# A change to a kernel

A Trainium2 kernel in raw Bass. Each change is traced through the code before it is run; then its result is given, and at the end why.

## The inputs

From the reference program:

~~~python
kernel_name = 'mk_prb_d2_jaxref_r8_6b1a92'
~~~

The reference program's inputs, by name, type and shape:

~~~text
L0_attn_hidden_states: float32 [2, 1024, 256]
L0_attn_W_qkvz: float32 [256, 12288]
L0_attn_W_ba: float32 [256, 64]
L0_attn_conv_w: float32 [8192, 4]
L0_attn_dt_bias: float32 [32]
L0_attn_A_log: float32 [32]
L0_attn_norm_w: float32 [128]
L0_attn_W_out: float32 [4096, 256]
L0_ffn_W_r: float32 [8, 256]
L0_ffn_b_r: float32 [8]
L0_ffn_W1: float32 [1024, 256]
L0_ffn_b1: float32 [1024]
L0_ffn_W2: float32 [256, 1024]
L0_ffn_b2: float32 [256]
L0_ffn_A1: float32 [8, 8, 256]
L0_ffn_B1: float32 [8, 1024, 8]
L0_ffn_A2: float32 [8, 8, 1024]
L0_ffn_B2: float32 [8, 256, 8]
L1_attn_Wq: float32 [16, 256]
L1_attn_Wk: float32 [16, 256]
L1_attn_Wog: float32 [256, 256]
L1_attn_Wig: float32 [256, 256]
L1_attn_Wo: float32 [256, 256]
L1_attn_g_norm_w: float32 [256]
L1_ffn_w_gate: float32 [256, 1024]
L1_ffn_w_up: float32 [256, 1024]
L1_ffn_w_down: float32 [1024, 256]
~~~

## The kernel

This version passes the check below. Parts that the changes do not touch are left out, as marked.

~~~python
from contextlib import ExitStack, contextmanager
import concourse.bass as bass
from concourse import mybir
F32 = mybir.dt.float32
U32 = mybir.dt.uint32
ALU = mybir.AluOpType
ACT = mybir.ActivationFunctionType
AX = mybir.AxisListType
P = 128
B, T, D = 2, 1024, 256
KT = D // P
C = T // P
NT = B * C
HK, HV, DK = 16, 32, 128
U = 4
STEPS = HK * C
PAIRS = STEPS // 2
# ... lines 18 to 20 left out
UNIT = P * (P + 1)
LN_EPS = 1e-5
class Step:
    def __init__(self, i, off):
        self.i, self.off = i, off
        self.live = i is not None or 0 <= off < STEPS
        self.c = off % C
    def count(self, own, per):
        return own if self.i is None else per * self.i + own
    def at(self, scale=1, add=0):
        return self.count(scale * self.off + add, scale * SLOTS)
    def done(self, back=0):
        return self.at(1, 1 - back)
    def pairs(self, scale=1, add=0):
        return self.count(scale * (self.off // 2) + add, scale * SLOTS // 2)
    def head(self, scale=1, add=0):
        return self.count(scale * (self.off // C) + add, scale * SLOTS // C)
class Slot:
# ... lines 39 to 42 left out
    def off(self, lag):
        return self.k - lag
@contextmanager
def phase_semaphores(nc):
    held = []
    def new(name):
        held.append(nc.alloc_semaphore(name))
# ... lines 50 to 53 left out
def masks(nc, ctx):
    sb = lambda n, s, d=F32: ctx.enter_context(nc.sbuf_tensor(n, s, d))
# ... lines 56 to 61 left out
    made = ctx.enter_context(nc.semaphore("masks_made"))
    m["made"] = made
    with nc.Block() as block:
        @block.gpsimd
        def _(pool):
# ... lines 67 to 71 left out
                               base=0, pattern=[[-1, P]], channel_multiplier=1)
            pool.affine_select(out=m["le"][:], in_=m["le"][:], compare_op=ALU.is_ge, fill=0.0,
                               base=0, pattern=[[1, P]], channel_multiplier=-1)
            pool.affine_select(out=m["gt"][:], in_=m["gt"][:], compare_op=ALU.is_ge, fill=0.0,
# ... lines 76 to 93 stand in the diff
        ykq = [sb(f"ykq{r}", [P, 2, B, 256]) for r in range(4)]
        yv = sb("yv", [P, 2, B, 256])
        gs = [sb(f"gs{r}", [P, NKIND, U]) for r in range(8)]
        ty = [sb(f"ty{r}", [P, 10, 4]) for r in range(8)]
# ... lines 98 to 118 left out
        S = sb("S", [P, U, P])
# ... lines 120 to 128 left out
        bank = [ctx.enter_context(nc.psum_tensor(f"bank{i}", [P, 512], F32)) for i in range(8)]
        bU = [b[:].rearrange("p (u n) -> p u n", u=U) for b in bank]
        bB = [b[:].rearrange("p (b n) -> p b n", b=B) for b in bank]
        bH = [b[:, 0:256].rearrange("p (u n) -> p u n", u=U) for b in bank]
        bG = [b[:, 256:512].rearrange("p (u n) -> p u n", u=U) for b in bank]
        nd = nc.dram_tensor("blk_n", (2 * U * UNIT,), F32, kind="Internal").ap()
        td = nc.dram_tensor("blk_t", (2 * U * UNIT,), F32, kind="Internal").ap()
        wd = nc.dram_tensor("blk_w", (2 * U * UNIT,), F32, kind="Internal").ap()
        def units(d, first, n):
            return bass.AP(tensor=d.tensor, offset=first * UNIT, ap=[[P, P], [UNIT, n], [1, P]])
        def diagonal(d, a):
# ... lines 140 to 147 stand in the diff
                            "up_mm", "au_mm", "g_tp", "out_mm"))
        (x16_mm, w1_mm, w2_mm, w3_mm, x64_mm, w64_mm) = (ev(n) for n in (
            "x16_mm", "w1_mm", "w2_mm", "w3_mm", "x64_mm", "w64_mm"))
        (xs_rdy, w1_rdy, w2_rdy, w3_rdy, t64_rdy, xs64_rdy, w64_rdy) = (ev(n) for n in (
            "xs_rdy", "w1_rdy", "w2_rdy", "w3_rdy", "t64_rdy", "xs64_rdy", "w64_rdy"))
        (tanh_rdy, zt_rdy, oq_rdy, ssq_rdy, exp_rdy, kd_rdy, vb_rdy, ssg_rdy, araw_rdy, braw_rdy, gT_rdy, gatn_rdy) = (
            ev(n) for n in ("tanh_rdy", "zt_rdy", "oq_rdy", "ssq_rdy", "exp_rdy", "kd_rdy", "vb_rdy", "ssg_rdy",
                            "araw_rdy", "braw_rdy", "gT_rdy", "gatn_rdy"))
        (acc_rdy, R_rdy, zz_rdy, y_rdy, Us_rdy, N_rdy, S_rdy, o_rdy, gat_rdy, attn_rdy) = (ev(n) for n in (
            "acc_rdy", "R_rdy", "zz_rdy", "y_rdy", "Us_rdy", "N_rdy", "S_rdy", "o_rdy", "gat_rdy", "attn_rdy"))
        tap_a = {k: ev(f"tap{k}a_rdy") for k in (2, 1, 0)}
        tap_b = {k: ev(f"tap{k}b_rdy") for k in (2, 1, 0)}
        (gs_rdy, gtri_rdy, ET_rdy, halo_rdy, sse_rdy, nrm_rdy, nn_rdy, der_rdy, o1_rdy, o2_rdy, o3_rdy, sc_rdy) = (
            ev(n) for n in ("gs_rdy", "gtri_rdy", "ET_rdy", "halo_rdy", "sse_rdy", "nrm_rdy", "nn_rdy", "der_rdy",
                            "o1_rdy", "o2_rdy", "o3_rdy", "sc_rdy"))
# ... lines 163 to 168 stand in the diff
        ROWS = 14
        def pipeline(eng, body):
            for n in range(SLOTS):
                body(Slot(None, n))
            with nc.Fori(1, STEPS // SLOTS, engines=[eng.engine], hint_back_edge=True) as i:
                for k in range(SLOTS):
                    body(Slot(i, k))
            for n in range(STEPS, STEPS + 10):
                body(Slot(None, n))
        def ends(eng, s, sem, t, back=0):
            if s.i is None:
                wait(eng, sem, min(t.done(back), STEPS))
# ... lines 181 to 187 left out
        def last_chunk(s, back):
            return s.off(back) - (STEPS - C) if s.i is None and s.off(back) >= STEPS - C else None
# ... lines 190 to 193 left out
        with nc.Block() as block:
            @block.sync
            def _(sp):
                wq = ins["L0_attn_W_qkvz"].rearrange("(k p) (h c) -> p k h c", p=P, h=HK)
                wo = ins["L0_attn_W_out"].rearrange("(h p) n -> p h n", p=P)
                cw = ins["L0_attn_conv_w"].rearrange("(n p) k -> p n k", p=P)
                sp.dma_start(nw[:], ins["L0_attn_norm_w"].rearrange("(p a) -> p a", a=1)).then_inc(nw_in, 16)
                sp.wait_ge(setup, 1)
                sp.dma_start(units(td, 0, 2 * U), conv[0][:].rearrange("p j b n -> p (j b) n").rearrange(
                    "p a (c n) -> p (a c) n", n=P)).then_inc(tz_in, 16)
                sp.dma_start(units(wd, 0, 2 * U), conv[0][:].rearrange("p j b n -> p (j b) n").rearrange(
                    "p a (c n) -> p (a c) n", n=P)).then_inc(tz_in, 16)
                def weights(s):
# ... lines 207 to 213 stand in the diff
                        h = bass.ds(t.head(), 1)
                        sp.dma_start(wkq[:, :, 0:P], wq[:, :, h, P:2 * P]).then_inc(wkq_in, 16)
# ... lines 216 to 222 stand in the diff
                        h = bass.ds(t.head(), 1)
                        sp.dma_start(wv[:], wq[:, :, h, 2 * P:4 * P]).then_inc(wv_in, 16)
                        sp.dma_start(cv[:], cw[:, bass.ds(t.head(2, 2 * HK), 2), :]).then_inc(wv_in, 16)
                    if t.c == 5:
# ... lines 227 to 229 left out
                        sp.dma_start(wz[:], wq[:, :, bass.ds(t.head(), 1), 4 * P:6 * P]).then_inc(wz_in, 16)
                    if t.c == 7:
# ... lines 232 to 234 left out
                        sp.dma_start(wout[:], wo[:, bass.ds(t.head(2), 2), :]).then_inc(wo_in, 16)
                def base_out(s):
                    t = s.back(4)
                    if not t.live or t.c % 2:
                        return
                    rows, made, before, sent, solved = (held(sp, v) for v in (
                        t.pairs(ROWS, ROWS), t.pairs(1, 1), t.pairs(32), t.pairs(16, 16), t.at(1, -2)))
                    r = t.c // 2 % 2
                    sp.wait_ge(m["made"], 2)
                    wait(sp, row_rdy, rows)
                    wait(sp, t_in, before)
                    sp.wait_ge(tz_in, 32)
                    sp.dma_start(blocks(td), Tb[:]).then_inc(t_out, 16)
                    sp.wait_ge(m["made"], 2)
                    wait(sp, base_rdy, made)
                    wait(sp, w_in, before)
                    sp.dma_start(blocks(wd), Wb[:]).then_inc(w_out, 16)
                    sp.wait_ge(m["made"], 2)
                    wait(sp, t_out, sent)
                    wait(sp, u_mm, solved)
                    for a in range(2):
                        sp.dma_start(Tp[r][64 * a:64 * a + 64].rearrange("p c u n -> p (c u) n"),
                                     diagonal(td, a)).then_inc(t_in, 16)
                    sp.wait_ge(m["made"], 2)
                    wait(sp, w_out, sent)
                    for a in range(2):
                        sp.dma_start(Wp[r][64 * a:64 * a + 64].rearrange("p c u n -> p (c u) n"),
                                     diagonal(wd, a)).then_inc(w_in, 16)
                def dump(s):
# ... lines 264 to 268 left out
                    wait(sp, N_rdy, made)
                    wait(sp, blk_in, read)
                    sp.dma_start(units(nd, U * (t.c % 2), U), N[t.c % RING][:]).then_inc(n_out, 16)
                    if t.c % 2:
                        sp.wait_ge(m["made"], 2)
                        wait(sp, n_out, sent)
                        wait(sp, base_rdy, free)
                        sp.dma_start(Bk[:], blocks(nd)).then_inc(blk_in, 16)
                def body(s):
                    weights(s)
                    base_out(s)
                    dump(s)
                pipeline(sp, body)
                sp.wait_ge(t_in, 32 * PAIRS)
                sp.wait_ge(w_in, 32 * PAIRS)
            @block.gpsimd
            def _(pool):
                pool.memset(conv[0][:], 0.0).then_inc(setup, 1)
                pool.memset(S[:], 0.0)
                pool.memset(Wf[:], 0.0)
                pool.memset(mhalf[:], -0.5)
                pool.memset(mkX[:], -1.0)
                pool.wait_ge(m["made"], 2)
                for u in range(U):
                    last = pool.tensor_copy(le4[:, u, :], m["le"][:])
                last.then_inc(setup, 1)
                pool.wait_ge(setup, 2)
                pool.affine_select(out=mkX[:], in_=mkX[:], compare_op=ALU.is_ge, fill=0.0, base=-16,
                                   pattern=[[-16, 8], [0, 16]], channel_multiplier=1).then_inc(setup, 1)
                pool.wait_ge(setup, 3)
                pool.affine_select(out=mkX[:], in_=mkX[:], compare_op=ALU.is_ge, fill=0.0, base=63,
                                   pattern=[[64, 2], [0, 64]], channel_multiplier=-1).then_inc(setup, 1)
                gflat = gates[:].rearrange("p t k u -> p (t k u)")
# ... lines 302 to 367 left out
                def base_start(t):
                    read, sent = held(pool, t.pairs(16, 16)), held(pool, t.pairs(16))
                    pool.wait_ge(m["made"], 2)
                    pool.wait_ge(blk_in, read)
                    wait(pool, t_out, sent)
                    wait(pool, w_out, sent)
# ... lines 374 to 379 left out
                def base_row(t, j):
# ... lines 381 to 387 left out
                    pool.tensor_tensor(Tb[:, j + 1:, 0:j], Tb[:, j + 1:, 0:j], tmp, ALU.subtract).then_inc(row_rdy, 1)
# ... lines 389 to 424 left out
            def _(pe):
                pe.wait_ge(setup, 4)
# ... lines 427 to 438 left out
                def x16(s):
# ... lines 440 to 445 left out
                    wait(pe, t_in, loaded)
# ... lines 447 to 451 left out
                def w1(s):
# ... lines 453 to 458 left out
                    wait(pe, w_in, loaded)
# ... lines 460 to 489 left out
                def x64(s):
# ... lines 491 to 493 left out
                    T = Tp[t.c // 2 % 2][:, t.c % 2]
# ... lines 495 to 511 left out
                def front(s):
                    t = s.back(S_F)
                    if not t.live:
                        return
                    y = kq_of(t)
                    wait(pe, y_rdy, t.pairs(2, 1))
                    wait(pe, kd_rdy, t.done(1))
                    for j in range(2):
                        for b in range(B):
                            i = pe.transpose(bU[2][:, 2 * j + b], chunk(y, t, j, b), m["ident"][:])
                    i.then_inc(kq_tp, 1)
                    wait(pe, N_rdy, t.done(1))
                    wait(pe, attn_rdy, t.done(1))
                    for b in range(B):
                        i = pe.matmul(bB[3][:, b], chunk(y, t, 0, b), y[:, :, b, (t.c % 2) * P:(t.c % 2 + 1) * P],
                                      start=True, stop=True)
                    i.then_inc(gram_mm, 1)
                    pe.wait_ge(gtri_rdy, t.done())
                    wait(pe, zz_rdy, t.done(4))
                    ends(pe, s, araw_rdy, t, -1)
                    pe.matmul(bank[1][:], m["gt"][:], gtri[:].rearrange("p u n -> p (u n)"), start=True,
                              stop=True).then_inc(dt_mm, 1)
# ... lines 534 to 544 left out
                def project(s, j):
# ... lines 546 to 549 left out
                    if t.c % 2:
                        pe.wait_ge(wv_in, t.head(32, 32))
                    else:
                        pe.wait_ge(wkq_in, t.head(64, 64))
# ... lines 554 to 565 left out
                def zproj(s):
# ... lines 567 to 569 left out
                    pe.wait_ge(wz_in, t.head(16, 16))
                    wait(pe, araw_rdy, min(t.done(-S_L), STEPS) if t.i is None else t.done(-S_L))
                    ends(pe, s, exp_rdy, t, S_F - S_L)
                    ends(pe, s, zz_rdy, t, 1)
                    for b in range(B):
                        for k in range(KT):
                            n = 2 * t.c + b
                            i = pe.matmul(bB[1][:, b], xnT[:, k, n * P:(n + 1) * P], wz[:, k, :],
# ... lines 578 to 600 left out
                def gated_tp(s):
                    t = s.back(S_E)
# ... lines 603 to 605 left out
                    wait(pe, o_rdy, min(t.done(-1), STEPS) if t.i is None else t.done(-1))
# ... lines 607 to 609 left out
                def project_out(s):
                    t = s.back(S_E)
# ... lines 612 to 614 left out
                    wait(pe, wo_in, t.head(16, 16))
                    wait(pe, braw_rdy, min(t.done(-S_E), STEPS) if t.i is None else t.done(-S_E))
                    ends(pe, s, vb_rdy, t, S_F - S_E)
# ... lines 618 to 622 left out
                def norm_tp(s):
                    c = last_chunk(s, S_E + 3)
                    if c is None or c >= C:
                        return
                    pe.wait_ge(ln_xn, c + 1)
                    pe.wait_ge(kd_rdy, STEPS)
                    if c:
                        pe.wait_ge(ln_out, c)
                    for k in range(KT):
# ... lines 632 to 637 stand in the diff
                    x16(s)
                    front(s)
                    solve(s)
                    w1(s)
# ... lines 642 to 645 left out
                    w3(s)
                    project(s, 1)
                    x64(s)
                    gated_tp(s)
# ... lines 650 to 655 stand in the diff
                act.wait_ge(setup, 4)
                act.wait_ge(nw_in, 16)
                def silu(s):
                    t = s.back(S_S)
# ... lines 660 to 668 left out
                    act.activation(y[:], conv[t.c % 2][:], ACT.Tanh, scale=0.5).then_inc(tanh_rdy, 1)
# ... lines 670 to 676 left out
                def from_state(s):
# ... lines 678 to 682 left out
                    for u in range(U):
                        i = act.activation(oq[:, u, :], bU[7][:, u], ACT.Copy, scale=gs[t.c][:, GAM, u:u + 1])
# ... lines 685 to 693 left out
                def expo(s):
# ... lines 695 to 698 left out
                    wait(act, N_rdy, t.done(1))
                    wait(act, attn_rdy, t.done(1))
                    act.activation(ET[:], bU[1], ACT.Exp).then_inc(exp_rdy, 1)
                def kdec(s):
# ... lines 703 to 707 left out
                    for u in range(U):
                        i = act.activation(kd[t.c % RING][:, u, :], bU[2][:, u // 2], ACT.Copy, scale=gs[t.c][:, DEC, u:u + 1])
                    i.then_inc(kd_rdy, 1)
                def vscale(s):
# ... lines 712 to 717 left out
                    for u in range(U):
                        i = act.activation(vb[t.c % RING][:, u, :], bU[0][:, u], ACT.Copy,
# ... lines 720 to 729 left out
                def evac(s, j):
# ... lines 731 to 737 left out
                    act.activation(raw[h][:, j, :, 3:], bB[1 - j], ACT.Copy)
                    act.activation(conv[h][:, j], bB[1 - j], ACT.Copy,
                                   scale=(cv if h else ckq)[:, j, 3:4]).then_inc(braw_rdy if j else araw_rdy, 1)
                def xev64(s):
# ... lines 742 to 745 left out
                    act.activation(Xs64[64:], bH[5][64:], ACT.Copy, scale=-1.0).then_inc(xs64_rdy, 1)
                def gtev(s):
                    t = s.back(S_E)
# ... lines 749 to 751 left out
                    for b in range(B):
                        i = act.activation(gT[:].rearrange("p (h v) (b n) -> p b v h n", h=2, b=B)[:, b],
                                           bank[6][:, 256 * b:256 * b + 256].rearrange("p (v h n) -> p v h n", v=2, h=2),
                                           ACT.Copy, scale=nw[:, 0:1])
                    i.then_inc(gT_rdy, 1)
                def normed(s):
                    t = s.back(S_E)
# ... lines 759 to 761 left out
                    for u in range(U):
                        i = act.activation(gatn[:, u, :], gat[:, u, :], ACT.Copy, scale=ty[t.c][:, SC, u:u + 1])
                    i.then_inc(gatn_rdy, 1)
                def norm_ev(s):
                    c = last_chunk(s, S_E + 3)
                    if c is None or c >= C:
                        return
# ... lines 769 to 774 stand in the diff
                    from_state(s)
                    norms(s)
                    expo(s)
                    normed(s)
                    kdec(s)
                    vscale(s)
                    evac(s, 0)
                    squares(s)
                    evac(s, 1)
# ... lines 784 to 789 stand in the diff
                dve.wait_ge(setup, 4)
                for h in (slice(0, 64), slice(64, P)):
                    i = dve.tensor_copy(mkP[h], mkX[h, h])
                i.then_inc(setup, 1)
                dve.wait_ge(setup, 5)
# ... lines 795 to 800 left out
                def accumulate(s):
                    t = s.back(S_E + 1)
# ... lines 803 to 805 left out
                    a = acc[:, 2 * t.c:2 * t.c + 2, :].rearrange("p b d -> p (b d)")
                    dve.tensor_tensor(a, a, bank[0][:], ALU.add).then_inc(acc_rdy, 1)
                def norm_stats(s):
                    c = last_chunk(s, S_E + 1)
                    if c is None or c >= C:
                        return
                    dve.wait_ge(acc_rdy, STEPS - C + c + 1)
                    for n in (2 * c, 2 * c + 1):
                        i = dve.bn_stats(lst[:, n, :], acc[:, n, :])
# ... lines 815 to 819 left out
                def norm_apply(s):
                    c = last_chunk(s, S_E + 2)
                    if c is None or c >= C:
                        return
                    dve.wait_ge(ln_rs, c + 1)
                    for n in (2 * c, 2 * c + 1):
                        i = dve.tensor_scalar(xn[:, n, :], acc[:, n, :], lmv[:, n:n + 1, 0], lrs[:, n:n + 1],
                                              ALU.subtract, ALU.mult)
# ... lines 828 to 866 left out
                def add_w3(s):
# ... lines 868 to 870 left out
                    W, T = Wp[t.c // 2 % 2], Tp[t.c // 2 % 2][0:64, t.c % 2]
# ... lines 872 to 894 left out
                def strict(s):
# ... lines 896 to 902 left out
                    wait(dve, n_out, t.at(16, 16 - 16 * RING))
# ... lines 904 to 907 left out
                    i.then_inc(N_rdy, 1)
                def attention(s):
# ... lines 910 to 917 left out
                    i.then_inc(attn_rdy, 1)
                def update(s):
# ... lines 920 to 923 left out
                    for u in range(U):
                        i = dve.scalar_tensor_tensor(out=S[:, u, :], in0=S[:, u, :], scalar=gs[t.c][:, GLAST, u:u + 1],
# ... lines 926 to 939 left out
                def taps(s, j):
# ... lines 941 to 944 left out
                    cw = cv if h else ckq
                    done = tap_b if j else tap_a
                    dve.wait_ge(braw_rdy if j else araw_rdy, t.done())
                    for k in (2, 1, 0):
                        if k < 2:
                            dve.wait_ge(done[k + 1], t.done())
                        dve.scalar_tensor_tensor(out=conv[h][:, j], in0=raw[h][:, j, :, k:k + 256],
                                                 scalar=cw[:, j, k:k + 1], in1=conv[h][:, j], op0=ALU.mult,
# ... lines 953 to 976 left out
def routed_tiles(nc, ctx):
    sb = lambda n, sh, d=F32: ctx.enter_context(nc.sbuf_tensor(n, sh, d))
    return {
        "w1T": sb("w1T", [P, KT, FFN]), "w2A": sb("w2A", [P, FT, D + ER]), "b1c": sb("b1c", [P, FT]),
        "b2r": sb("b2r", [P, D]), "b1a": sb("b1a", [P, FFN]), "b1d": sb("b1d", [P, FFN]), "b2m": sb("b2m", [P, D]),
        "topw": sb("f_topw", [P, NT]), "wsum": sb("f_ws", [P, NT]), "sel": sb("f_sel", [P, NT, 2, E8]),
        "z1T": sb("f_z1T", [P, NT * P]), "rb": sb("f_rb", [P, NT * P]),
# ... lines 984 to 990 stand in the diff
    OUT = ("Wog", "Wig", "Wo")
    with ExitStack() as ctx:
        tmp = lambda n, sh, d=F32: ctx.enter_context(nc.sbuf_tensor(n, sh, d))
        sem = ctx.enter_context(phase_semaphores(nc))
# ... lines 995 to 1014 left out
        half = tmp("ln_half", [P, NT])
        lg = tmp("f_lg", [P, NT, E8])
        mx = tmp("f_mx", [P, NT])
# ... lines 1018 to 1025 left out
        tp = [ctx.enter_context(nc.psum_tensor(f"tp{i}", [P, 512], F32)) for i in range(4)]
        psA = ctx.enter_context(nc.psum_tensor("psA", [P, 3, 512], F32))
        x_in, low_in, small_in, w1_in, w2_in, out_in, rest_in = (sem("in_" + n) for n in (
            "x", "low", "small", "w1", "w2", "out", "rest"))
        stats_rdy, mv_rdy, ve_rdy, rstd_rdy, xn_rdy, low_rdy, pool_rdy = (sem("fr_" + n) for n in (
            "stats", "mv", "ve", "rstd", "xn", "low", "pool"))
# ... lines 1032 to 1036 left out
        with nc.Block() as block:
            @block.sync
            def _(sp):
                for b in range(B):
                    sp.dma_start(x[64 * b:64 * b + 64, :, :],
                                 ins["L0_attn_hidden_states"][b].rearrange("(n q) d -> q n d", q=64)).then_inc(x_in, 16)
                sp.dma_start(a1[:], ins["L0_ffn_A1"].rearrange("e r d -> (e r) d")).then_inc(small_in, 16)
                sp.dma_start(wr[:], ins["L0_ffn_W_r"]).then_inc(small_in, 16)
                sp.dma_start(b1s[:], ins["L0_ffn_b1"].rearrange("(t p) -> t p", p=P)).then_inc(small_in, 16)
                sp.dma_start(wqk[0:16], ins["L1_attn_Wq"]).then_inc(small_in, 16)
                sp.dma_start(wqk[16:32], ins["L1_attn_Wk"]).then_inc(small_in, 16)
                sp.dma_start(b1l[:], ins["L0_ffn_B1"].rearrange("e (p t) r -> p e t r", p=P)).then_inc(low_in, 16)
                sp.dma_start(b2l[:], ins["L0_ffn_B2"].rearrange("e (p t) r -> p e t r", p=P)).then_inc(low_in, 16)
                sp.dma_start(w1[:], ins["L0_ffn_W1"].rearrange("(t p) d -> p t d", p=P)).then_inc(w1_in, 16)
                sp.dma_start(w2[:], ins["L0_ffn_W2"].rearrange("(t p) f -> p t f", p=P)).then_inc(w2_in, 16)
                sp.dma_start(a2[:], ins["L0_ffn_A2"].rearrange("e r f -> (e r) f")).then_inc(w2_in, 16)
                for k in OUT:
                    sp.dma_start(ww[k][:], ins["L1_attn_" + k].rearrange("(t p) d -> p t d", p=P)).then_inc(out_in, 16)
                sp.dma_start(brr[:], ins["L0_ffn_b_r"].partition_broadcast(P)).then_inc(rest_in, 16)
                sp.dma_start(b2r[:], ins["L0_ffn_b2"].partition_broadcast(P)).then_inc(rest_in, 16)
                sp.dma_start(l2["gw"][:], ins["L1_attn_g_norm_w"].partition_broadcast(P)).then_inc(rest_in, 16)
# ... lines 1058 to 1063 stand in the diff
                sb_, leb, gtb, midb = sameb, l2["leb"], l2["gtb"], l2["midb"]
                pool.iota(ii[:], pattern=[[1, E8]], base=0, channel_multiplier=0)
                pool.memset(half[:], -0.5).then_inc(pool_rdy, 1)
                pool.wait_ge(pool_rdy, 1)
# ... lines 1068 to 1083 left out
                pool.tensor_tensor(rstd[:], rstd[:], half[:], ALU.pow).then_inc(rstd_rdy, 1)
                pool.tensor_tensor(leb[:], sb_[:], m["le"][:], ALU.mult)
                pool.tensor_tensor(gtb[:], sb_[:], m["gt"][:], ALU.mult)
                pool.tensor_copy(midb[:], sb_[:]).then_inc(pool_rdy, 1)
                pool.wait_ge(pool_rdy, 4)
                pool.memset(midb[32:64, :], 0.0)
                pool.memset(midb[96:128, :], 0.0).then_inc(pool_rdy, 1)
                pool.wait_ge(pool_rdy, 5)
                pool.tensor_tensor(midb[:], leb[:], midb[:], ALU.subtract).then_inc(pool_rdy, 1)
# ... lines 1093 to 1095 left out
                for j in range(NQ):
                    pool.wait_ge(group_out, G_XN + KT * (j + 1))
                    for k in range(KT):
                        for c in range(2 * j, 2 * j + 2):
                            cols = slice(256 * c, 256 * c + 256)
                            pool.tensor_copy(xnT[:, k, cols].rearrange("p (b h n) -> p h b n", b=B, h=2),
                                             xnS[:, k, cols].rearrange("p (h b n) -> p h b n", b=B, h=2))
            @block.tensor
            def _(pe):
                def bank(g):
# ... lines 1106 to 1108 left out
                def small(g):
                    t = bank(g)
# ... lines 1111 to 1117 left out
                def low(g, h):
                    t = bank(g)
# ... lines 1120 to 1124 left out
                def first(g, k, h):
# ... lines 1126 to 1190 left out
            def _(act):
                def bank(g):
# ... lines 1193 to 1198 left out
                act.activation(b1c[:], t[:, 224:232], ACT.Copy).then_inc(group_out, 1)
                for h in range(2):
# ... lines 1201 to 1204 left out
                    act.activation(into(b1d, slice(ER, P)), t[ER:P], ACT.Copy).then_inc(group_out, 1)
                t = bank(G_LOW + 2)
                act.activation(b2m[:].rearrange("p (n t) -> p t n", t=KT), t[:, 0:D].rearrange("p (t n) -> p t n", t=KT),
                               ACT.Copy).then_inc(group_out, 1)
                for k in range(KT):
                    for h in range(2):
                        t = bank(G_W1 + 2 * k + h)
                        act.activation(w1T[:, k, 512 * h:512 * h + 512], t[:], ACT.Copy).then_inc(group_out, 1)
                for k in range(KT):
                    for h in range(2):
                        t = bank(G_W2 + 2 * k + h)
                        act.activation(w2A[:, 4 * h:4 * h + 4, k * P:(k + 1) * P], quad(t), ACT.Copy).then_inc(group_out, 1)
                t = bank(G_W2 + 4)
                act.activation(w2A[:, :, D:], t[:].rearrange("p (f n) -> p f n", f=FT), ACT.Copy).then_inc(group_out, 1)
                for j, k in enumerate(OUT):
                    t = bank(G_OUT + j)
                    act.activation(l2["wT"][k][:].rearrange("p c n -> p (c n)"), t[:], ACT.Copy).then_inc(group_out, 1)
                for j in range(NQ):
                    for k in range(KT):
                        t = bank(G_XN + KT * j + k)
                        act.activation(xnS[:, k, 512 * j:512 * j + 512], t[:], ACT.Copy).then_inc(group_out, 1)
                act.wait_ge(r_dve, 3)
                act.activation(pr[:], lg[:], ACT.Exp).then_inc(r_exp, 1)
                for j in range(NQ):
                    t = bank(G_Z1 + j)
                    act.activation(z1T[:, 512 * j:512 * j + 512], t[:], ACT.Copy, scale=2.0).then_inc(group_out, 1)
                for j in range(NQ):
                    t = bank(G_END + j)
                    act.activation(rb[:, 512 * j:512 * j + 512], t[:], ACT.Copy).then_inc(group_out, 1)
            @block.vector
            def _(v):
# ... lines 1236 to 1258 left out
                v.tensor_reduce(mx[:], lg[:], AX.X, ALU.max).then_inc(r_dve, 1)
                v.wait_ge(r_dve, 2)
                v.tensor_tensor(lg[:], lg[:], over(mx[:]), ALU.subtract).then_inc(r_dve, 1)
                v.wait_ge(r_exp, 1)
                v.tensor_reduce(mx[:], pr[:], AX.X, ALU.add).then_inc(r_dve, 1)
                v.wait_ge(r_dve, 4)
                v.reciprocal(rs[:], mx[:]).then_inc(r_dve, 1)
# ... lines 1266 to 1273 left out
                v.reciprocal(mx[:], top[:, :, 0]).then_inc(r_ratio, 1)
# ... lines 1275 to 1279 left out
                v.tensor_tensor(rs[:], top[:, :, 1], mx[:], ALU.mult).then_inc(r_ratio, 1)
# ... lines 1281 to 1297 left out
                v.tensor_tensor(oh[:, 0], oh[:, 0], oh[:, 1], ALU.subtract).then_inc(r_self, 1)
# ... lines 1299 to 1302 left out
def routed_loop(nc, ins, m, r, x, xn, xnT, gates):
    w1T, w2A, b1c, b2r, b1a, b1d, b2m, topw, wsum, sel, z1T, rb, wba, dtb, alog, xnS = (r[k] for k in (
        "w1T", "w2A", "b1c", "b2r", "b1a", "b1d", "b2m", "topw", "wsum", "sel", "z1T", "rb", "wba", "dtb", "alog", "xnS"))
    with ExitStack() as ctx:
        sb = lambda n, sh, d=F32: ctx.enter_context(nc.sbuf_tensor(n, sh, d))
        sem = ctx.enter_context(phase_semaphores(nc))
# ... lines 1309 to 1334 left out
        with nc.Block() as block:
# ... lines 1336 to 1404 left out
            def _(act):
                def first(g):
# ... lines 1407 to 1415 left out
                    act.activation(hb[s % 2][:, f, :], psH[:, g % 3, :], ACT.Copy).then_inc(base_rdy, 1)
# ... lines 1417 to 1440 left out
            def _(v):
# ... lines 1442 to 1481 left out
                def gate_sum():
# ... lines 1483 to 1485 left out
                    v.tensor_tensor(xa[:], bav[:, :, :, 2:4],
                                    dtb[:].rearrange("p (a h q) -> p a h q", a=1, q=2).broadcast_to([P, NT, HK, 2]),
# ... lines 1488 to 1505 left out
                def gate_end():
                    v.wait_ge(act_rdy, 5)
                    v.tensor_scalar(gates[:, :, NGAM, :], gates[:, :, GAM, :], -1.0, None, ALU.mult)
                    v.memset(steps[:, :, C - 1, DEC:GLAST + 1, :], 0.0).then_inc(gate_self, 1)
# ... lines 1510 to 1533 left out
def second_layer(nc, ins, m, l2, x, xn, xnT, out):
    DQ, H2 = 16, 64
    F, FT = 1024, 8
    with ExitStack() as ctx:
        sb = lambda n, sh, d=F32: ctx.enter_context(nc.sbuf_tensor(n, sh, d))
        sem = ctx.enter_context(phase_semaphores(nc))
        wg = sb("wg", [P, KT, F])
# ... lines 1541 to 1547 stand in the diff
            tmp = lambda n, sh: c2.enter_context(nc.sbuf_tensor(n, sh, F32))
            q = tmp("a_q", [P, NT, DQ])
            k = tmp("a_k", [P, NT, DQ])
            mx = tmp("a_mx", [P, NT])
            sm = tmp("a_sm", [P, NT])
# ... lines 1553 to 1559 stand in the diff
            with nc.Block() as block:
                @block.sync
                def _(sp):
                    sp.dma_start(wg[:], ins["L1_ffn_w_gate"].rearrange("(k p) f -> p k f", p=P)).then_inc(wide_in, 16)
                    sp.dma_start(wu[:], ins["L1_ffn_w_up"].rearrange("(k p) f -> p k f", p=P)).then_inc(wide_in, 16)
                    sp.dma_start(wd[:], ins["L1_ffn_w_down"].rearrange("(t p) d -> p t d", p=P)).then_inc(wide_in, 16)
                @block.gpsimd
                def _(g):
# ... lines 1568 to 1577 stand in the diff
                    i.then_inc(pe_s, 1)
                    pe.wait_ge(dve_s, 8)
                    for n in range(NT):
                        i = pe.matmul(psg[0:2 * DQ, n:n + 1], gfB[:, n, :], m["ones"][:, 0:1], start=True, stop=True)
                    i.then_inc(pe_s, 1)
                @block.scalar
                def _(a):
                    a.wait_ge(dve_s, 2)
                    a.activation(q[:], q[:], ACT.Exp)
                    a.activation(k[:], k[:], ACT.Tanh, scale=0.5).then_inc(act_s, 1)
                    a.wait_ge(dve_s, 6)
# ... lines 1589 to 1610 stand in the diff
                    v.reciprocal(sm[:], sm[:]).then_inc(dve_s, 1)
                    v.wait_ge(dve_s, 4)
                    v.tensor_tensor(q[:], q[:], bc(sm), ALU.mult).then_inc(dve_s, 1)
                    kf = k[:].rearrange("p n d -> p (n d)")
                    v.tensor_scalar(kf, kf, 1.0, 0.5, ALU.add, ALU.mult).then_inc(dve_s, 1)
                    v.memset(gfB[:], 0.0).then_inc(dve_s, 1)
                    v.wait_ge(dve_s, 7)
                    v.wait_ge(act_s, 3)
                    v.tensor_copy(gfB[0:H2, :, 0:DQ], gf[0:H2])
                    v.tensor_copy(gfB[H2:P, :, DQ:], gf[H2:P]).then_inc(dve_s, 1)
                    v.wait_ge(act_s, 4)
                    v.wait_ge(pk_zero, 1)
                    v.tensor_tensor(pk[:, :, 0:DQ], q[:], ex[:, 0], ALU.mult)
                    v.tensor_tensor(pk[:, :, DQ:2 * DQ], k[:], ex[:, 1], ALU.mult)
                    for b, r in enumerate((slice(0, H2), slice(H2, P))):
                        v.tensor_tensor(pk[r, :, 32 + DQ * b:48 + DQ * b], q[r], ex[r, 2], ALU.mult)
                        i = v.tensor_tensor(pk[r, :, 64 + DQ * b:80 + DQ * b], k[r], ex[r, 3], ALU.mult)
                    i.then_inc(dve_s, 1)
        qmT = sb("qmT", [DQ, P])
        kmT = sb("kmT", [DQ, P])
        qBT = sb("qBT", [2 * DQ, P])
        at = sb("at", [P, P])
        S = sb("a_S", [2 * DQ, D])
# ... lines 1634 to 1642 left out
        on = [sb(f"a_on{r}", [P, D]) for r in range(2)]
# ... lines 1644 to 1655 left out
        bG = [ctx.enter_context(nc.psum_tensor(f"t_G{i}", [P, 512], F32)) for i in range(2)]
        bU, bH, bY, bT, bA, bO = (ctx.enter_context(nc.psum_tensor("t_" + i, [P, 512], F32)) for i in (
# ... lines 1658 to 1674 left out
        with nc.Block() as block:
# ... lines 1676 to 1695 left out
            def _(pe):
                pe.wait_ge(init, 1)
                pe.wait_ge(wide_in, 48)
                def rows_tp(n):
# ... lines 1700 to 1703 left out
                    pe.transpose(bT[0:2 * DQ, 2 * P:3 * P], pk[:, n, 32:64], m["ident"][:]).then_inc(t_tp, 1)
# ... lines 1705 to 1723 left out
                def attend(n):
# ... lines 1725 to 1727 left out
                    pe.matmul(bO[:, 0:D], at[:], xn[:, n, :], start=False, stop=True).then_inc(o_mm, 1)
                    pe.matmul(bA[0:2 * DQ, 0:D], pk[:, n, 64:96], xn[:, n, :], start=True, stop=True).then_inc(s_mm, 1)
# ... lines 1730 to 1790 left out
            def _(s):
# ... lines 1792 to 1796 left out
                def final_ev(n):
                    s.wait_ge(f_tp, n + 1)
                    wait(s, y_mm, n)
                    s.activation(fT[:].rearrange("p c n -> p (c n)"), bT[:, 0:D], ACT.Copy).then_inc(fT_rdy, 1)
# ... lines 1801 to 1804 left out
                def rows_ev(n):
# ... lines 1806 to 1810 left out
                    s.activation(qBT[:], bT[0:2 * DQ, 2 * P:3 * P], ACT.Copy).then_inc(t_rdy, 1)
                def o_ev(n):
                    s.wait_ge(o_mm, n + 1)
                    wait(s, on_rdy, n - 1)
                    s.activation(os_[n % 2][:], bO[:, 0:D], ACT.Copy).then_inc(o_rdy, 1)
                    wait(s, s1_rdy, n - 1)
                    s.activation(sq[:], bO[:, 0:D], ACT.Square, accum_out=ss[n % 2][:, 0:1]).then_inc(ss_rdy, 1)
                def o_tev(n):
                    s.wait_ge(oT_tp, n + 1)
                    wait(s, go_mm, n)
                    s.activation(oT[:].rearrange("p c n -> p (c n)"), bT[:, 0:D], ACT.Copy).then_inc(oT_rdy, 1)
                def size(n, i):
                    s.wait_ge(h_rdy[i], n + 1)
                    wait(s, c_rdy, n)
                    half = slice(i * 512, (i + 1) * 512)
                    s.activation(a[:, half], h[n % 2][:, half], ACT.Abs).then_inc(a_rdy, 1)
                def hidden_ev(n, i):
                    s.wait_ge(h_tp[i], n + 1)
                    wait(s, y_mm, n - 1)
                    s.activation(hT[n % 2][:, 4 * i:4 * i + 4, :].rearrange("p t n -> p (t n)"), bH[:],
                                 ACT.Copy).then_inc(hTa_rdy[i], 1)
# ... lines 1832 to 1850 left out
            def _(v):
# ... lines 1852 to 1884 left out
                def causal(n):
                    v.wait_ge(a_mm, n + 1)
                    wait(v, o_mm, n)
                    v.tensor_tensor(at[:], bA[:, 0:P], leb[:], ALU.mult).then_inc(at_rdy, 1)
                def state(n):
                    v.wait_ge(s_mm, n + 1)
                    wait(v, s_rdy, n)
                    v.scalar_tensor_tensor(out=S[:], in0=S[:], scalar=GL[:, n:n + 1], in1=bA[0:2 * DQ, 0:D],
                                           op0=ALU.mult, op1=ALU.add).then_inc(s_rdy, 1)
                def sparsify(n):
# ... lines 1895 to 1901 left out
                    v.tensor_tensor(wins[:], d1[:, :, 1:5], d1[:, :, 0:4], ALU.subtract).then_inc(w_rdy, 1)
                    v.wait_ge(w_rdy, n + 1)
                    v.tensor_tensor(wins[:, :, 0:2], wins[:, :, 0:2], d2[:], ALU.add)
                    v.tensor_tensor(wins[:, :, 2:4], wins[:, :, 2:4], d2[:], ALU.subtract).then_inc(w2_rdy, 1)
                    v.wait_ge(w2_rdy, n + 1)
                    v.tensor_tensor(wins[:, :, 0:1], wins[:, :, 0:1], d3[:], ALU.add)
                    v.tensor_tensor(wins[:, :, 3:4], wins[:, :, 3:4], d3[:], ALU.subtract).then_inc(w3_rdy, 1)
# ... lines 1909 to 1928 left out
def build(nc, ins, out):
    with ExitStack() as ctx:
        sb = lambda n, sh, d=F32: ctx.enter_context(nc.sbuf_tensor(n, sh, d))
        m = masks(nc, ctx)
        x = sb("x", [P, NT, D])
        xnT = sb("xnT", [P, KT, NT * P])
        xn = sb("xn", [P, NT, D])
# ... lines 1936 to 1941 stand in the diff
            "midb": sb("midb", [P, P]),
# ... lines 1943 to 1953 stand in the diff
    "L0_attn_W_qkvz",
    "L0_attn_W_ba",
    "L0_attn_conv_w",
    "L0_attn_dt_bias",
# ... lines 1958 to 1981 left out
def kernel(**inputs):
# ... lines 1983 to 1987 left out
    arrays, ins = {}, {}
    for name in _INS:
        a = _np.ascontiguousarray(inputs[name])
        arrays[f"in_{name}_dram"] = a
        ins[name] = nc.dram_tensor(f"in_{name}_dram", a.shape, _mybir.dt.from_np(a.dtype), kind="ExternalInput").ap()
    out = nc.dram_tensor("out_0_dram", _OUT, F32, kind="ExternalOutput").ap()
    build(nc, ins, out)
    r = _run(nc, [arrays], core_ids=[0])
    return r.results[0]["out_0_dram"]
~~~

## The check

Each version is built for the chip and then run in the instruction-level simulator with its race detector on. The run must end, and the outputs must be finite and agree with the reference within bounds. A version can fail by a data race, a semaphore race, a deadlock, NaN or inf, wrong values, a read of memory that it has not written, or a refusal by the build. The simulator fills memory that was never written with NaN and refuses most reads of bytes that still belong to an earlier tile.

## Change 1, to the kernel above

~~~diff
--- before.py
+++ after.py
@@ -76,18 +76,15 @@
                                base=-1, pattern=[[-1, P]], channel_multiplier=1).then_inc(made, 1)
             pool.wait_ge(made, 2)
     return m
-def delta_rule(nc, ins, m, acc, xn, xnT, gates):
+def delta_rule(nc, ins, m, l2, hd, acc, xn, xnT, gates):
     S_P, S_S, S_F, S_L, S_D, S_E = 0, 1, 2, 5, 6, 7
     RING = 4
     with ExitStack() as ctx:
         sb = lambda n, sh, d=F32: ctx.enter_context(nc.sbuf_tensor(n, sh, d))
         ev = ctx.enter_context(phase_semaphores(nc))
-        wkq = sb("wkq", [P, KT, 256])
-        wv = sb("wv", [P, KT, 256])
+        wkq, wv, ckq, cv, wkq_in, wv_in = (hd[k] for k in ("wkq", "wv", "ckq", "cv", "wkq_in", "wv_in"))
         wz = sb("wz_h", [P, KT, 256])
         wout = sb("wout_h", [P, 2, D])
-        ckq = sb("ckq", [P, 2, 4])
-        cv = sb("cv", [P, 2, 4])
         nw = sb("nw", [P, 1])
         raw = [sb(f"raw{h}", [P, 2, B, 259]) for h in range(2)]
         conv = [sb(f"conv{h}", [P, 2, B, 256]) for h in range(2)]
@@ -140,8 +137,8 @@
             return bass.AP(tensor=d.tensor, offset=a * 64 * (P + 1), ap=[[P, 64], [UNIT, 2 * U], [1, 64]])
         def blocks(d):
             return bass.AP(tensor=d.tensor, offset=0, ap=[[16 * (P + 1), 64], [P, 16], [1, 16]])
-        (setup, wkq_in, wv_in, wz_in, wo_in, nw_in, tz_in, n_out, blk_in, t_out, t_in, w_out, w_in) = (ev(n) for n in (
-            "setup", "wkq_in", "wv_in", "wz_in", "wo_in", "nw_in", "tz_in", "n_out", "blk_in", "t_out", "t_in", "w_out",
+        (setup, wz_in, wo_in, nw_in, tz_in, n_out, blk_in, t_out, t_in, w_out, w_in) = (ev(n) for n in (
+            "setup", "wz_in", "wo_in", "nw_in", "tz_in", "n_out", "blk_in", "t_out", "t_in", "w_out",
             "w_in"))
         (pa_mm, pb_mm, z_mm, kq_tp, v_tp, gram_mm, dt_mm, ks_mm, qs_mm, u_mm, up_mm, au_mm, g_tp, out_mm) = (
             ev(n) for n in ("pa_mm", "pb_mm", "z_mm", "kq_tp", "v_tp", "gram_mm", "dt_mm", "ks_mm", "qs_mm", "u_mm",
@@ -163,6 +160,7 @@
         base_in, tmp_rdy, row_rdy, base_rdy = ev("base_in"), ev("tmp_rdy"), ev("row_rdy"), ev("base_rdy")
         ln_st, ln_mv, ln_ve, ln_rs, ln_xn, ln_tp, ln_out = (ev("ln1_" + n) for n in (
             "st", "mv", "ve", "rs", "xn", "tp", "out"))
+        qk_mm, qk_out = ev("ln1_qk_mm"), ev("ln1_qk_out")
         lst = sb("ln1_stats", [P, NT, 6])
         lmv = sb("ln1_mv", [P, NT, 2])
         lrs = sb("ln1_rstd", [P, NT])
@@ -207,7 +205,8 @@
                     t = s.back(S_P)
                     if not t.live:
                         return
-                    if t.c == 0:
+                    first = t.i is None and t.off < C
+                    if t.c == 0 and not first:
                         free = held(sp, t.at(1, -1))
                         sp.wait_ge(m["made"], 2)
                         wait(sp, y_rdy, free)
@@ -216,7 +215,7 @@
                         sp.dma_start(wkq[:, :, P:], wq[:, :, h, 0:P]).then_inc(wkq_in, 16)
                         sp.dma_start(ckq[:, 0:1, :], cw[:, bass.ds(t.head(1, HK), 1), :]).then_inc(wkq_in, 16)
                         sp.dma_start(ckq[:, 1:2, :], cw[:, h, :]).then_inc(wkq_in, 16)
-                    if t.c == 1:
+                    if t.c == 1 and not first:
                         free = held(sp, t.at(1, -1))
                         sp.wait_ge(m["made"], 2)
                         wait(sp, y_rdy, free)
@@ -632,6 +631,21 @@
                         for h in range(2):
                             i = pe.transpose(bU[2][:, 2 * k + h], xn[:, 2 * c + h, k * P:(k + 1) * P], m["ident"][:])
                     i.then_inc(ln_tp, 1)
+                def low_rank(s):
+                    c = last_chunk(s, S_E + 3)
+                    if c is None or c >= C:
+                        return
+                    pe.wait_ge(ln_out, c + 1)
+                    pe.wait_ge(attn_rdy, STEPS)
+                    pe.wait_ge(N_rdy, STEPS)
+                    if c:
+                        pe.wait_ge(qk_out, c)
+                    for h in range(2):
+                        n = 2 * c + h
+                        for k in range(KT):
+                            i = pe.matmul(bank[3][:, 32 * h:32 * h + 32], xnT[:, k, n * P:(n + 1) * P], l2["wqkT"][:, k, :],
+                                          start=(k == 0), stop=(k == KT - 1))
+                    i.then_inc(qk_mm, 1)
                 def body(s):
                     state_in(s)
                     w64(s)
@@ -650,6 +664,7 @@
                     zproj(s)
                     project_out(s)
                     norm_tp(s)
+                    low_rank(s)
                 pipeline(pe, body)
             @block.scalar
             def _(act):
@@ -769,6 +784,13 @@
                     act.wait_ge(ln_tp, c + 1)
                     act.activation(xnT[:, :, 256 * c:256 * c + 256], bank[2][:].rearrange("p (k n) -> p k n", k=KT),
                                    ACT.Copy).then_inc(ln_out, 1)
+                def low_rank_ev(s):
+                    c = last_chunk(s, S_E + 3)
+                    if c is None or c >= C:
+                        return
+                    act.wait_ge(qk_mm, c + 1)
+                    act.activation(l2["qk"][:, 2 * c:2 * c + 2, :].rearrange("p n d -> p (n d)"), bank[3][:, 0:64],
+                                   ACT.Copy).then_inc(qk_out, 1)
                 def body(s):
                     silu(s)
                     ztanh(s)
@@ -784,6 +806,7 @@
                     xev64(s)
                     gtev(s)
                     norm_ev(s)
+                    low_rank_ev(s)
                 pipeline(act, body)
             @block.vector
             def _(dve):
@@ -984,7 +1007,7 @@
         "xnS": sb("xnS", [P, KT, NT * P]),
         "wba": sb("wba", [P, KT, 4 * HK]), "dtb": sb("dtb", [P, HV]), "alog": sb("alog", [P, HV]),
     }
-def front(nc, ins, m, l2, r, x, xn, xnT):
+def front(nc, ins, m, l2, r, hd, x, xn, xnT):
     xnS = r["xnS"]
     w1T, w2A, b1c, b2r, b1a, b1d, b2m, topw, wsum, sel, z1T, rb = (r[k] for k in (
         "w1T", "w2A", "b1c", "b2r", "b1a", "b1d", "b2m", "topw", "wsum", "sel", "z1T", "rb"))
@@ -1058,6 +1081,14 @@
                 sp.dma_start(r["wba"][:], ins["L0_attn_W_ba"].rearrange("(k p) n -> p k n", p=P)).then_inc(rest_in, 16)
                 sp.dma_start(r["dtb"][:], ins["L0_attn_dt_bias"].partition_broadcast(P)).then_inc(rest_in, 16)
                 sp.dma_start(r["alog"][:], ins["L0_attn_A_log"].partition_broadcast(P)).then_inc(rest_in, 16)
+                wq = ins["L0_attn_W_qkvz"].rearrange("(k p) (h c) -> p k h c", p=P, h=HK)
+                cw = ins["L0_attn_conv_w"].rearrange("(n p) k -> p n k", p=P)
+                sp.dma_start(hd["wkq"][:, :, 0:P], wq[:, :, 0, P:2 * P]).then_inc(hd["wkq_in"], 16)
+                sp.dma_start(hd["wkq"][:, :, P:], wq[:, :, 0, 0:P]).then_inc(hd["wkq_in"], 16)
+                sp.dma_start(hd["ckq"][:, 0:1, :], cw[:, HK:HK + 1, :]).then_inc(hd["wkq_in"], 16)
+                sp.dma_start(hd["ckq"][:, 1:2, :], cw[:, 0:1, :]).then_inc(hd["wkq_in"], 16)
+                sp.dma_start(hd["wv"][:], wq[:, :, 0, 2 * P:4 * P]).then_inc(hd["wv_in"], 16)
+                sp.dma_start(hd["cv"][:], cw[:, 2 * HK:2 * HK + 2, :]).then_inc(hd["wv_in"], 16)
                 sp.wait_ge(rest_in, 96)
             @block.gpsimd
             def _(pool):
@@ -1541,7 +1572,7 @@
         wu = sb("wu", [P, KT, F])
         wd = sb("wd", [P, FT, D])
         wide_in = sem("wide_in")
-        wqkT, wT, gw, leb, gtb, midb = (l2[k] for k in ("wqkT", "wT", "gw", "leb", "gtb", "midb"))
+        qk, wT, gw, leb, gtb, midb = (l2[k] for k in ("qk", "wT", "gw", "leb", "gtb", "midb"))
         pk = sb("pk", [P, NT, 96])
         GL = sb("GL", [2 * DQ, NT])
         with ExitStack() as c2:
@@ -1553,7 +1584,6 @@
             gf = tmp("a_gf", [P, NT, DQ])
             gfB = tmp("a_gfB", [P, NT, 2 * DQ])
             ex = tmp("a_ex", [P, 4, NT, DQ])
-            psq = c2.enter_context(nc.psum_tensor("psq", [P, NT, 2 * DQ], F32))
             psc = c2.enter_context(nc.psum_tensor("psc", [P, 3, 512], F32))
             psg = c2.enter_context(nc.psum_tensor("psg", [P, 512], F32))
             pe_s, act_s, dve_s, pk_zero = (c2.enter_context(nc.semaphore("ag_" + n)) for n in ("pe", "act", "dve", "zero"))
@@ -1568,10 +1598,6 @@
                     g.memset(pk[:], 0.0).then_inc(pk_zero, 1)
                 @block.tensor
                 def _(pe):
-                    for n in range(NT):
-                        for c in range(KT):
-                            i = pe.matmul(psq[:, n, :], xnT[:, c, n * P:(n + 1) * P], wqkT[:, c, :], start=(c == 0), stop=(c == KT - 1))
-                    i.then_inc(pe_s, 1)
                     pe.wait_ge(act_s, 3)
                     for j, w in enumerate((midb, leb, gtb)):
                         i = pe.matmul(psc[:, j, 0:256], w[:], gf[:].rearrange("p n d -> p (n d)"), start=True, stop=True)
@@ -1589,22 +1615,21 @@
                     a.activation(gf[:], k[:], ACT.Exp).then_inc(act_s, 1)
                     a.wait_ge(act_s, 2)
                     a.activation(gf[:], gf[:], ACT.Ln, bias=1.0).then_inc(act_s, 1)
-                    a.wait_ge(pe_s, 2)
+                    a.wait_ge(pe_s, 1)
                     v = lambda j: psc[:, j, 0:256].rearrange("p (n d) -> p n d", d=DQ)
                     a.activation(ex[:, 0], v(0), ACT.Exp, scale=-1.0)
                     a.activation(ex[:, 1], v(0), ACT.Exp)
                     a.activation(ex[:, 2], v(1), ACT.Exp, scale=-1.0)
                     a.activation(ex[:, 3], v(2), ACT.Exp, scale=-1.0).then_inc(act_s, 1)
-                    a.wait_ge(pe_s, 3)
+                    a.wait_ge(pe_s, 2)
                     a.activation(GL[:], psg[0:2 * DQ, 0:NT], ACT.Exp, scale=-1.0).then_inc(act_s, 1)
                 @block.vector
                 def _(v):
                     bc = lambda t: t[:].unsqueeze(2).broadcast_to([P, NT, DQ])
-                    v.wait_ge(pe_s, 1)
-                    v.tensor_reduce(mx[:], psq[:, :, 0:DQ], AX.X, ALU.max)
-                    v.tensor_copy(k[:], psq[:, :, DQ:]).then_inc(dve_s, 1)
+                    v.tensor_reduce(mx[:], qk[:, :, 0:DQ], AX.X, ALU.max)
+                    v.tensor_copy(k[:], qk[:, :, DQ:]).then_inc(dve_s, 1)
                     v.wait_ge(dve_s, 1)
-                    v.tensor_tensor(q[:], psq[:, :, 0:DQ], bc(mx), ALU.subtract).then_inc(dve_s, 1)
+                    v.tensor_tensor(q[:], qk[:, :, 0:DQ], bc(mx), ALU.subtract).then_inc(dve_s, 1)
                     v.wait_ge(act_s, 1)
                     v.tensor_reduce(sm[:], q[:], AX.X, ALU.add).then_inc(dve_s, 1)
                     v.wait_ge(dve_s, 3)
@@ -1936,6 +1961,7 @@
         l2 = {
             "wqkT": sb("wqkT", [P, KT, 32]),
             "wT": {k: sb("wT_" + k, [P, KT, D]) for k in ("Wog", "Wig", "Wo")},
+            "qk": sb("l1_qk", [P, NT, 32]),
             "gw": sb("gw", [P, D]),
             "leb": sb("leb", [P, P]),
             "gtb": sb("gtb", [P, P]),
@@ -1943,11 +1969,14 @@
         }
         with ExitStack() as c2:
             gates = c2.enter_context(nc.sbuf_tensor("gates", [P, STEPS, NKIND, U], F32))
+            hd = {k: c2.enter_context(nc.sbuf_tensor(k, sh, F32)) for k, sh in (
+                ("wkq", [P, KT, 256]), ("wv", [P, KT, 256]), ("ckq", [P, 2, 4]), ("cv", [P, 2, 4]))}
+            hd["wkq_in"], hd["wv_in"] = nc.alloc_semaphore("wkq_in"), nc.alloc_semaphore("wv_in")
             with ExitStack() as c3:
                 r = routed_tiles(nc, c3)
-                front(nc, ins, m, l2, r, x, xn, xnT)
+                front(nc, ins, m, l2, r, hd, x, xn, xnT)
                 routed_loop(nc, ins, m, r, x, xn, xnT, gates)
-            delta_rule(nc, ins, m, x, xn, xnT, gates)
+            delta_rule(nc, ins, m, l2, hd, x, xn, xnT, gates)
         second_layer(nc, ins, m, l2, x, xn, xnT, out)
 _INS = [
     "L0_attn_hidden_states",
~~~

### Trace

1. The hunks, in order.
 - `delta_rule` takes `l2, hd`. `wkq, wv, ckq, cv` and semaphores `wkq_in, wv_in` come from `hd`; the local allocations and the two `ev` names go.
 - New `qk_mm`, `qk_out`.
 - `weights`: `first` skips the head-0 loads at c==0 and c==1.
 - `low_rank` on PE: matmuls into `bank[3][:, 0:64]` from `xnT` and `l2["wqkT"]`, after `norm_tp`.
 - `low_rank_ev` on ACT: `bank[3]` to `l2["qk"]`, after `norm_ev`.
 - `front`: six DMAs on the sync queue for head 0.
 - `second_layer`: `psq` and its matmuls go; `qk` is read from SBUF; `pe_s` waits drop by one.
 - `build`: allocates `l1_qk`, the `hd` tiles and two semaphores.

2. Head-0 load counts. Old `wkq` loads per head are four DMAs, 64; PE waits `t.head(64, 64)`, 64 for head 0. `front` issues four with `wkq_in`: 64. For `wv_in`, `wv` and `cv` give 32, matching `t.head(32, 32)`. Head 1 brings 128 and 64. The counts agree.

3. Slices in `front`. `wkq[:, :, 0:P]` from `wq[:, :, 0, P:2 * P]`: [128, 2, 128] on each side. The old source with `bass.ds(h,1)` had a size-1 dim, same elements. `ckq[:, 0:1, :]` from `cw[:, HK:HK + 1, :]`, matching `t.head(1, HK)`=16. `ckq[:, 1:2, :]` from `cw[:, 0:1, :]`. `cv` from `cw[:, 32:34, :]`, matching `t.head(2, 2*HK)`=32. Row counts: conv channels are 64·128, so 34 fits. Values match.

4. Which loads does `first` skip? `t = s.back(S_P)`, S_P = 0; offsets 0 and 1 are in the prologue with `t.i is None`. Does the epilogue also satisfy `t.off < C`? Its offsets are at least STEPS=128 with S_P=0, so `t.live` is false. In loop slots `t.i` is not None. SLOTS is in omitted lines, but `pipeline`'s `Slot(None, n)` prologue covers n < SLOTS, and the loop starts at i = 1 with offset SLOTS·i+k. SLOTS is a multiple of C since `head` uses SLOTS // C, so the skip covers head 0 exactly. `first` spans c==0..7, but the conditions at c==5, 7 do not test it, so wz and wout are untouched.

5. Do skipped waits matter? At c==0, `held(sp, t.at(1,-1))` returns a value; for offset 0 it was -1, offset 1 gave 0. These waits guarded earlier readers, of which there are none for head 0. Sync then continues. No semaphore consumer is lost.

6. Are the front DMAs complete and ordered across phases? `front` ends with `sp.wait_ge(rest_in, 96)`, which does not cover `hd` DMAs. They may be in flight during `routed_loop`. The destinations live in `c2`, outside `c3`, so no tile overlaps them while in flight. The semaphores come from `nc.alloc_semaphore` directly, not `phase_semaphores`, so they are not freed or cleared at phase end, provided the omitted body of `phase_semaphores` clears only names in `held`. The PE waits on 64 and 32 close the reads of `wkq` and `wv`. ACT's reads of `ckq`, `cv` happen in `evac` after the PE matmul, which waited for the same 64/32; DVE's `taps` follow `araw_rdy`/`braw_rdy`. Transitive order holds.

7. Could two groups on `wkq_in` race? Head 1's DMA follows the `y_rdy` wait, which follows consumption of head 0, after 64 was met. No later increment can fill the head-0 count. Does any block-end drain or semaphore reset hit these? A reset would appear in lines 50 to 53, which are omitted; `hd` semaphores are not in `held`.

8. Are the semaphores at zero when first used? They are fresh from `alloc_semaphore`, never freed. 256 hardware semaphores exist on the core per the Trainium skill's overview, of which some are reserved. Delta's own count is two lower and two higher (`qk_mm`, `qk_out`), so its held total becomes +2 net with the two in `hd` counted. The listed names run to about 95; `front` and `routed_loop` gain two each, from smaller totals.

9. SBUF space. In `delta_rule` the four tiles move outward: no change, plus `l1_qk` NT·32·4 = 16·128 = 2048 B. In `front` and `routed_loop` growth is 2·2048 + 2·32 + 2048 = 6208 B. Gates is 128·NKIND·4·4 = 2048·NKIND bytes. Printed sizes in `routed_tiles`: w1T 8 KiB, w2A 8·(256+ER)·4 (ER≤64, about 10 KiB), z1T 8, rb 8, xnS 16, b1a and b1d 4 each, b2r/b2m 2, plus x, xn, xnT 16 each (48). Front temporaries w1, w2, ww add 8+8+6 and low-rank ones. With NKIND 6, gates is 12 KiB; the sum of the figures above is a little over 140 KiB without left-out tiles. The full total cannot be formed, since lines 995 to 1014 and 1309 to 1334 are left out.

10. `low_rank` on PE: does `bank[3]` have other users then? `front` writes `bB[3]` (gram), read by DVE `strict` and `attention`, signalled by `N_rdy` and `attn_rdy`. `pe.wait_ge(attn_rdy, STEPS)` and `N_rdy, STEPS` cover all steps. Last gram is step 127 at slot 129. `last_chunk(s, 10)` gives c = off - 120, so c=0 at slot 130: after the last gram on PE. Does any other stage use bank 3? `ks`, `qs`, `u` and the `w*` stages are in left-out lines; `bank[3]` is printed only for gram. `front` waits `N_rdy`/`attn_rdy` of the previous step before rewriting, which suggests it is gram's own bank.

11. Does the epilogue reach all chunks? `range(STEPS, STEPS + 10)` ends at 137: c = 137-10-120 = 7 if `off(lag) = k - lag`. c=0: 130-10=120=STEPS-C. All eight run. The check `last_chunk` requires `s.i is None`, true.

12. Deadlock check. At slot 130 PE waits `attn_rdy` 128: attention for step 127 runs on DVE after its exp and gram. The PE lag is slot 130; exp for step 127 on ACT is at slot about 129 and needs dt from `front` at slot 129. Could DVE's or ACT's completion of step 127 need a PE stage later than slot 130's `low_rank`? `front` and `project_out` sit earlier in the body. `norm_tp` already waits `kd_rdy, STEPS` and `ln_xn, c+1`. Attention reads gram and ET (from dt_mm), both at slot 129; `N_rdy` likewise. `vb`, solve follow later but need not gate attention, except through ring frees: `strict` waits `n_out` from DMA. A DVE order where `attention` for 127 sits behind `update` or `accumulate` of earlier steps: these need earlier PE slots. `accumulate` lag is 8, its `project_out` lag 7 at an earlier PE slot. In PE body `low_rank` is last in slot 130, so DVE slot ≤ 130 work depends only on PE slot ≤ 130 work already issued.

13. `ln_out` ≥ c+1 in PE: ACT `norm_ev` at the same slot after `ln_tp`, issued before `low_rank`. ACT then `low_rank_ev` waits `qk_mm`. Between, ACT at slot 130 waits nothing on later PE. `qk_out, c` comes from the prior slot. No cycle.

14. PSUM collision and accumulation: ACT reads `bank[3]` after `qk_mm`; PE rewrites after `qk_out`. The two groups h=0,1 in one bank run k=0,1 start/stop in sequence, so the second start clearing bits does not harm the finished first sums (Trainium skill's PSUM page: bits, not data). DVE is finished by `attn_rdy`.

15. `xnT` readers and writers. ACT writes columns 256c of `xnT` at `norm_ev`; `low_rank` reads 256c..256c+255 after `ln_out`. `n=2c+h`, columns n·128: identical. `wqkT` is written in `front`, earlier Block. `xn` is read earlier by `norm_tp`.

16. `second_layer`. `qk` column order: n·32 with 0:16 q, 16:32 k, same as `psq`. ACT writes [128, 64] to `2c:2c+2`. It is complete at block end, as the Block ends before `second_layer` begins. `pe_s`: first increment now after psc matmuls (1), psg (2); waits 1 and 2 match. DVE's in-place chain: `mx` reduce then `dve_s` 1 and wait; `q` reads mx after. In-order completion of `tensor_reduce` before `tensor_copy`'s increment is as before. PE now starts by `act_s, 3`. VectorE two inputs: `qk` and `mx`, both SBUF at partition 0, legal. `wqkT`, removed from the local unpack, has only the removed use in the printed code.

17. Does anything in the next Block depend on dropped waits? PE previously read `xnT` there first; later readers unaffected. `gf` etc. untouched.

18. Weighing: the riskiest access is the PE write to `bank[3]`, closed by `pe.wait_ge(attn_rdy, STEPS)` and `N_rdy`. Residual doubt lies in unformed SBUF space and the in-flight `hd` DMAs across Block ends, both closed as far as the printed lines go. The forecast is a pass.

Verdict before the run: it passes the check (chance of passing: 77 in 100).

### Result

The version failed with a data race.

~~~text
RaceCondition: Single-core race (core 0)
WRITE(conv0) without proper synchronization with prior op READ(conv0) that updates tz_in to 32, but this WRITE only waited on tz_in >= 0 since its last clear or decrement (35 increments before that are not counted). The prior op is SDMA packets on HWDGE queue of SP (qSPDynamicHW) engines 0,1,2,3,4,5,6,7,8,9,10,11,12,13,14,15 (#29 on engine 0).
Prior Instruction I-1995 :  SP DMACopy out=[dt.float32@blk_w_set:[[128, 128], [16512, 8], [1, 128]]] in=[dt.float32@conv0_set:[[1024, 128], [128, 8], [1, 128]]] queue=qSPDynamicHW mode=Copy oob_is_err=True cce_op=AluOpType.bypass single_packet=False ant_dge_precooked=True  update:S[tz_in]+=16
Current Instruction I-9685 : ACT Activation out=[dt.float32@conv0_set:[[1024, 128], [1, 512]]] in=[dt.float32@bank1_set:[[512, 128], [1, 512]], 0, dt.float32@ckq_set+3:[[8, 128], [1, 1]], 0] func=ActivationFunctionType.Copy  update:S[araw_rdy]++1
~~~

## Trying a fix

ACT's first `evac` writes `conv[0]` from `bank[1]`; the prior operation is SP's DMA from `conv[0]` to `wd`, second of the two that bring `tz_in` to 32. ACT never waits on `tz_in`; `base_out`'s wait is SP's own. Before the change, SP queued head 0's `wkq` loads behind those copies. In each ring their writes came after the copies' reads, so PE's wait for `wkq_in` at 64 ordered `evac` too. Change 1's `if t.c == 0 and not first:` drops those loads; `front` queues them before the copies, so 64 proves nothing about `conv[0]`. One repair is to put both copies before ACT's first write. A wait at ACT's start does so, and DVE's `taps` follow through `araw_rdy` and `braw_rdy`. No other printed place shows the same slip.

~~~diff
--- before.py
+++ after.py
@@ -671,4 +671,5 @@
                 act.wait_ge(setup, 4)
                 act.wait_ge(nw_in, 16)
+                act.wait_ge(tz_in, 32)
                 def silu(s):
                     t = s.back(S_S)
~~~

Only the two zeroing copies raise `tz_in` in the printed code, 16 each, so 32 means both have finished reading `conv[0]`. They need only `setup` at 1, and ACT already waits for 4, so no cycle arises; space and other counts stay. The run stopped early in `delta_rule`, so a later fault could still show: left-out users of `bank[3]`, or the changed `second_layer`. Their printed waits look complete, which makes a pass likely. Chance of passing: 85 in 100.

The patched version passed the check.

The run confirms that waiting for both fills before ACT's pipeline clears the race, and that the outputs pass; the patched version was not run on a chip. The patch cures the fault and keeps the whole change. It gives up a possible overlap: ACT's work before its first write of `conv[0]` now waits too. "ACT's first `evac`" is an inference: the message gives no step, and part of `evac` is left out.

## Why change 1 failed

The deciding rule is on the Trainium skill's DMA page: when a later descriptor in one queue of one DMA engine completes, an earlier one has finished reading. Before the change this protected the fills' source, through `pe.wait_ge(wkq_in, t.head(64, 64))` and then PE's matmul. The rule works ring by ring: the message puts the second fill on engines 0 to 15, and a load whose slowest dimension is 128 partitions uses all 16 too, so the full count of 64 covered every ring. The rule orders nothing for a load queued ahead of the fills.

A chip could be harmed too (not run): no printed wait orders the fills' reads before ACT's write of `conv[0]`, so nonzero values could enter `td` or `wd`.

The trace in hindsight. Step 5 went wrong. It held that the skipped loads mattered only through their own waits, "These waits guarded earlier readers, of which there are none for head 0", and closed with "No semaphore consumer is lost." Removing the DMAs also removed their place in the sync queue, and that place was not examined. Step 6 then closed with "Transitive order holds", having followed only `wkq`, `wv`, `ckq` and `cv`; the buffer `evac` writes, `conv[0]`, was not asked about.

The printed code gives the clue. Just above `weights` stand two DMAs with `conv[0][:]` as source, and in the failing version the printed wait on their `tz_in` is in `base_out`, on sync; the patched version adds one on ACT. Asking what put `evac`'s first write after those reads would have led to `wkq_in`. Step 18 named `bank[3]` as the riskiest access, while the race sat beside the removed DMAs.

To carry over. When DMAs are removed from a queue, or moved to an earlier place or to another queue, list the DMAs they used to follow there. For each such DMA's source buffer, check whether its next writer was ordered only through the semaphore of the DMAs that left.
